# A change to a kernel

A Trainium2 kernel in raw Bass. Each change is traced through the code before it is run; then its result is given, and at the end why.

## The inputs

The reference program's inputs, by name, type and shape:

~~~text
x: float32 [16, 128, 256]
ctx_1024: float32 [16, 128, 256]
fside_BxS2_0: float32 [16, 128]
g_xattn: float32 [1]
g_ffn: float32 [1]
L0_xattn_Wq: float32 [256, 256]
L0_xattn_bq: float32 [256]
L0_xattn_Wk: float32 [256, 256]
L0_xattn_bk: float32 [256]
L0_xattn_Wv: float32 [256, 256]
L0_xattn_bv: float32 [256]
L0_xattn_Wo: float32 [256, 256]
L0_xattn_bo: float32 [256]
L0_xattn_alpha_pos: float32 [16]
L0_xattn_alpha_neg: float32 [16]
L0_xattn_gamma: float32 []
L0_xattn_delta: float32 []
L0_ffn_gate_w: float32 [256, 8]
L0_ffn_gate_b: float32 [8]
L0_ffn_w1: float32 [8, 256, 1024]
L0_ffn_b1: float32 [8, 1024]
L0_ffn_w2: float32 [8, 1024, 256]
L0_ffn_b2: float32 [8, 256]
L0_ffn_ws1: float32 [256, 1024]
L0_ffn_bs1: float32 [1024]
L0_ffn_ws2: float32 [1024, 256]
L0_ffn_bs2: float32 [256]
~~~

## The kernel

This version passes the check below. Parts that the changes do not touch are left out, as marked.

~~~python
import concourse.bass as bass
from concourse import mybir
from contextlib import ExitStack
P = 128
B, T, D = 16, 128, 256
H, HD = 16, 16
E, HID = 8, 1024
N = B * T
DC = D // P
HC = HID // P
R = 4
HR = H // R
STEPS = B * R
PAIRS = B // 2
TOPK = 2
TR = 256
TH = TR // P
TILES = N * TOPK // TR + E - 1
GROUPS = N // 512
CLAMP = 0.2
EPS = 1e-5
ROW = D + 2
WS = 2 * 2 * DC * HID
W1H, W1L, W2H, W2L = (k * DC * HID for k in range(4))
EARLY = 4
PIECES = 4 * (1 + E)
# ... lines 27 to 32 stand in the diff
C_TOK = C_IOTA + E
C_PAD = C_TOK + B
C_TILE = C_PAD + TH
C_N = C_TILE + TILES
K_BQ, K_BK, K_BV, K_FR = 0, DC, 2 * DC, 3 * DC
K_BS1 = K_FR + B
K_B1 = K_BS1 + HC
K_GW = K_B1 + E * HC
K_N = K_GW + DC * E
# ... lines 42 to 45 left out
V_N = V_BS2 + D
def head(r, j):
    return 8 * (j // 2) + 2 * r + j % 2
def build(nc, x, ctxT, frac, wproj, consts, cols, rows, b2, wts, xs_dram, out):
    fp32, bf16 = mybir.dt.float32, mybir.dt.bfloat16
    i32, u32 = mybir.dt.int32, mybir.dt.uint32
    ALU, ACT, AX = mybir.AluOpType, mybir.ActivationFunctionType, mybir.AxisListType
    with ExitStack() as ctx:
        def sb(name, shape, dt=fp32):
            return ctx.enter_context(nc.sbuf_tensor(name, shape, dt))
        def sem(name):
            return ctx.enter_context(nc.semaphore(name))
        W = sb("W", [P, (1 + E) * WS], bf16)
        xres = sb("xres", [P, B * D])
        xT2 = sb("xT2", [P, 2 * DC * N], bf16)
        stage = sb("stage", [P, 2 * HID])
        hbuf = sb("hbuf", [P, DEEP, 512])
        hsplit = sb("hsplit", [P, DEEP, 2, 512], bf16)
        b2hl = sb("b2hl", [P, E * D], bf16)
        cst = sb("cst", [P, C_N])
        col = sb("col", [P, K_N])
        row = sb("row", [P, V_N])
# ... lines 68 to 98 left out
        wp = under(4 * DC * D)
# ... lines 100 to 109 left out
        st6 = pt("st6", [P, B, 6])
        mv1 = pt("mv1", [P, B, 2])
        mv2 = pt("mv2", [P, B, 2])
        rstd1 = pt("rstd1", [P, B])
        rstd2 = pt("rstd2", [P, B])
# ... lines 115 to 121 left out
        bqs = pt("bqs", [P, DC])
        bkm = pt("bkm", [P, 2, DC])
# ... lines 124 to 129 stand in the diff
        ix8 = ix8f.bitcast(u32)
        oh, ca = [oh0, oh1], [ca0, ca1]
        rank = under(2 * B * E).rearrange("p (k b e) -> p k b e", k=2, e=E)
        tcmp = under(TILES * E).rearrange("p (j e) -> p j e", e=E)
        selm = under(B * E, bf16).rearrange("p (b e) -> p b e", e=E)
        pay = under(4 * TOPK * ROW).rearrange("p (n k d) -> p n k d", n=4, k=TOPK)
        ixf = pt("ixf", [P, B, TOPK])
        wt = pt("wt", [P, B, TOPK])
# ... lines 138 to 141 left out
        posu = pt("posu", [P, TOPK, B], u32)
        place = pt("place", [P, 4, TOPK], u32)
        te_i = pt("te_i", [P, E], i32)
        te = [pt(f"te{k}", [P, E]) for k in range(3)]
        tef = pt("tef", [P, TILES])
        tei = pt("tei", [P, TILES], i32)
        b1t = pt("b1t", [P, 2, HC])
        idu = pt("idu", [P, 2, TH], u32)
# ... lines 150 to 156 stand in the diff
        pad_ready, pad_written = sem("pad_ready"), sem("pad_written")
        setup_act, setup_dve, setup_pool = sem("setup_act"), sem("setup_dve"), sem("setup_pool")
        ln1_stat, ln1_rstd = sem("ln1_stat"), sem("ln1_rstd")
        b2_done, converted = sem("b2_done"), sem("converted")
        xh_ready, xhT_ps, xhT_ready = sem("xh_ready"), sem("xhT_ps"), sem("xhT_ready")
        q_ps, q_ready, k_ps, k_ready = sem("q_ps"), sem("q_ready"), sem("k_ps"), sem("k_ready")
        v_ps, v_ready, pb_parts = sem("v_ps"), sem("v_ready"), sem("pb_parts")
        d_ready, pb_ready, xb_ready = sem("d_ready"), sem("pb_ready"), sem("xb_ready")
        s_ps, biased, scored, probs = sem("s_ps"), sem("biased"), sem("scored"), sem("probs")
        pt_ps, pt_hi, pt_lo, pv = sem("pt_ps"), sem("pt_hi"), sem("pt_lo"), sem("pv")
        o_ready, oT_ps, oT_ready, y_ps, x1_ready = (sem("o_ready"), sem("oT_ps"), sem("oT_ready"),
                                                    sem("y_ps"), sem("x1_ready"))
        dve_own, pool_own = sem("dve_own"), sem("pool_own")
        ln2_stat, ln2_rstd = sem("ln2_stat"), sem("ln2_rstd")
        xh2_ready, x2T_ps, x2_hi, x2_lo, gate_ps, gated = (sem("xh2_ready"), sem("x2T_ps"), sem("x2_hi"),
                                                         sem("x2_lo"), sem("gate_ps"), sem("gated"))
        wd_ready, we_ready, sel_ready, rank_ps, routed = (sem("wd_ready"), sem("we_ready"), sem("sel_ready"),
                                                        sem("rank_ps"), sem("routed"))
        pay_ready = sem("pay_ready")
        dispatched = [sem(f"dispatched{k}") for k in range(4)]
        su_ps, sg_ready, sd_used, acc_ready = sem("su_ps"), sem("sg_ready"), sem("sd_used"), sem("acc_ready")
        sh_ready = [sem("sh_pool"), sem("sh_dve")]
# ... lines 179 to 186 left out
        vh_done, rs_done, st_done, sh_hi, h_hi, acc_half = (sem("vh_done"), sem("rs_done"), sem("st_done"),
# ... lines 188 to 197 left out
        def wait_alone(eng, name, s, value):
            if name not in passed:
                passed[name] = sem(f"passed_{name}")
            eng.wait_ge(s, value)
            eng.sem_inc(passed[name], 1)
        def tiles(eng, body):
            body(0, 0, 2)
            body(1, 1, 2)
            with eng.Fori(1, TILES // 2 - 1) as i:
                body(2 * i, 0, 2)
# ... lines 208 to 213 stand in the diff
            return (R - len(MIXED)) * b + sum(k not in MIXED for k in range(r + 1))
        def scores_read(eng, b, r):
            if r in MIXED:
                eng.wait_ge(scored, R * b + r + 1)
# ... lines 218 to 225 stand in the diff
            return i * 2 * DC * HID + k * HID
        def first(b, n=1):
            return isinstance(b, int) and b < n
        block = ctx.enter_context(nc.Block())
        @block.sync
        def _(sp):
# ... lines 232 to 242 stand in the diff
                    sp.wait_ge(d_ready, b - 1)
# ... lines 244 to 279 stand in the diff
            def load_tile(j, par):
                if not first(j, 2):
                    sp.wait_ge(xsT_ps, j - 1)
                sp.dma_start(xs[par].rearrange("p (t d) -> p t d", d=D),
                             xs_dram[bass.ds(j * TR, TR), 0:D].rearrange("(t p) d -> p t d", p=P)).then_inc(xs_in[par], 16)
# ... lines 285 to 294 stand in the diff
        @block.gpsimd
        def _(pool):
            own = [0]
            def link(ins):
                own[0] += 1
                ins.then_inc(pool_own, 1)
                pool.wait_ge(pool_own, own[0])
            def inverse_deviation(rstd, mv, lo, hi):
                link(nc.gpsimd.tensor_scalar(rstd[:, lo:hi], mv[:, lo:hi, 1], EPS, None, ALU.add))
                return nc.gpsimd.tensor_tensor(rstd[:, lo:hi], rstd[:, lo:hi], mhalf[:, lo:hi], ALU.pow)
            nc.gpsimd.memset(mhalf[:], -0.5).then_inc(pool_own, 1)
            nc.gpsimd.memset(padt, 0.0).then_inc(pool_own, 1)
# ... lines 307 to 318 left out
            def seq(b, par):
# ... lines 320 to 332 left out
                for r in range(R):
                    if not first(b):
                        pool.wait_ge(scored, R * b + r - 3)
                    if r in MIXED:
                        nc.gpsimd.tensor_tensor(by_head(pb[r]), over_heads(dpos), over_keys(apd, r), ALU.mult).then_inc(pb_parts, 1)
                        wait_alone(pool, "pool", dneg_done, b + 1)
                        nc.gpsimd.tensor_tensor(by_head(pbn), over_heads(dneg[par]), over_keys(and_, r), ALU.mult).then_inc(pb_parts, 1)
                        pool.wait_ge(pb_parts, 2 * (len(MIXED) * b + MIXED.index(r) + 1))
                        nc.gpsimd.tensor_tensor(pb[r], pb[r], pbn, ALU.add).then_inc(pb_ready, 1)
                    else:
                        nc.gpsimd.tensor_tensor(by_head(pb[r]), over_heads(dpos), over_keys(apd, r), ALU.mult).then_inc(pb_ready, 1)
                pool.wait_ge(xh_ready, b + 1)
                xb = xres[:, bass.ds(b * D, D)]
                nc.gpsimd.tensor_tensor(xb, xb, bo_t, ALU.add).then_inc(xb_ready, 1)
            def piece_low(i, k):
                hi = W[:, bass.ds(piece_at(i, k), HID)]
                lo = W[:, bass.ds(piece_at(i, k) + DC * HID, HID)]
                pool.wait_ge(conv_hi, 2 * i + k + 1)
# ... lines 351 to 380 stand in the diff
                for k in range(TOPK):
# ... lines 382 to 387 stand in the diff
            for g in range(GROUPS):
                pool.wait_ge(out_written[g], 16)
            def add_tile(j, par):
                wait_alone(pool, "pool", y_ready, j + 1)
                for t in range(TH):
                    if t > 0:
                        wait_alone(pool, "pool", added[t - 1], 16 * (j + 1))
                    elif not first(j):
                        wait_alone(pool, "pool", added[TH - 1], 16 * j)
# ... lines 397 to 408 left out
        def _(act):
# ... lines 410 to 438 left out
            def high(n, k, wait_free):
                act.wait_ge(pt_ps, n + 1)
                if wait_free:
                    act.wait_ge(pv, n - 1)
                nc.scalar.activation(pth[k], psT[k][:], ACT.Copy).then_inc(pt_hi, 1)
# ... lines 444 to 450 left out
            def move_oT(b):
                act.wait_ge(oT_ps, b + 1)
                if not first(b):
                    act.wait_ge(y_ps, b)
                for c in range(DC):
                    ins = nc.scalar.activation(oT[:, c * T:(c + 1) * T], psM[:, c * T:(c + 1) * T], ACT.Identity,
                                               bias=col[:, K_BV + c:K_BV + c + 1])
                ins.then_inc(oT_ready, 1)
            def piece_high(i, k):
                act.wait_ge(ld_st[k], 16 * i + 16)
                nc.scalar.activation(W[:, bass.ds(piece_at(i, k), HID)], stage[:, k * HID:(k + 1) * HID], ACT.Copy).then_inc(conv_hi, 1)
            def seq(b, par):
                for r in range(R):
                    n = R * b + r
# ... lines 465 to 470 stand in the diff
                    if r == 1 and within(b + 1):
                        move_q(b + 1, 1 - par)
                    if r == 3 and within(b + 2):
# ... lines 474 to 481 stand in the diff
            move_k(0, 0, 1)
            move_xhT(0)
            move_q(0, 0)
# ... lines 485 to 500 stand in the diff
                if m >= DEEP:
# ... lines 502 to 517 stand in the diff
                    act.wait_ge(up_ps, 4 * (j - 1))
                nc.scalar.activation(xsT[par][:, 0:DC * TR], bank[6 + par][:, 0:DC * TR], ACT.Copy).then_inc(xs_hi, 1)
            def gelu_tile(j, par):
                act.wait_ge(b1_ready, j + 1)
                for q in range(4):
# ... lines 523 to 525 left out
                    for c in range(2):
                        ins = nc.scalar.activation(hbuf[:, q % 2, c * TR:(c + 1) * TR], bank[q][:, c * TR:(c + 1) * TR],
# ... lines 528 to 544 stand in the diff
            own = [0]
            def link(ins):
                own[0] += 1
                ins.then_inc(dve_own, 1)
                dve.wait_ge(dve_own, own[0])
            def stats1(b):
                if b % 4 == 0:
                    dve.wait_ge(ld_x[b // 4], 16)
# ... lines 553 to 560 stand in the diff
                                        ALU.subtract, ALU.mult).then_inc(xh_ready, 1)
            def values(b, par):
# ... lines 563 to 567 left out
                nc.vector.tensor_tensor(vl[par], psVY[:, 0:D], vh[par], ALU.subtract).then_inc(v_ready, 1)
# ... lines 569 to 604 left out
            def output(b, par):
                dve.wait_ge(pv, R * b + R)
                if not first(b):
                    dve.wait_ge(oT_ps, b)
                nc.vector.reciprocal(rs[:], sm[:, par, :]).then_inc(rs_done, 1)
                dve.wait_ge(rs_done, b + 1)
                for c in range(DC):
                    ins = nc.vector.tensor_tensor(
                        on[:, c * P:(c + 1) * P].rearrange("p (r e d) -> p r e d", r=R, e=2),
                        psO[:, c * P:(c + 1) * P].rearrange("p (r e d) -> p r e d", r=R, e=2),
                        rs[:].rearrange("p (r c e o) -> p c r e o", r=R, c=DC, o=1)[:, c].to_broadcast([P, R, 2, HD]),
                        ALU.mult)
                ins.then_inc(o_ready, 1)
            def residual(b):
                dve.wait_ge(y_ps, b + 1)
                dve.wait_ge(xb_ready, b + 1)
                xb = xres[:, bass.ds(b * D, D)]
# ... lines 622 to 627 stand in the diff
                    least(b, r, par)
# ... lines 629 to 635 left out
                    if r == 1 and not first(b):
                        output(b - 1, 1 - par)
                    if r == 2 and not first(b, 2):
# ... lines 639 to 651 stand in the diff
                        t[:, HR * r:HR * (r + 1)].rearrange("p (c e) -> p c e", e=2),
# ... lines 653 to 688 stand in the diff
                                                  rstd2[:, bass.ds(b, 1)], ALU.subtract, ALU.mult)
                ins.then_inc(xh2_ready, 1)
            def low2(i, k):
# ... lines 692 to 707 stand in the diff
            for b in range(B):
                ins = nc.vector.max(mx8[:, b, :], lg[:, b, :])
            link(ins)
            for b in range(B):
                ins = nc.vector.max_index(ix8[:, b, :], mx8[:, b, :], lg[:, b, :])
            link(ins)
            nc.vector.tensor_tensor(ed[:], mx8[:, :, 1], mx8[:, :, 0], ALU.subtract).then_inc(wd_ready, 1)
# ... lines 715 to 761 left out
            def payload(b):
                if b >= 4:
                    dve.wait_ge(dispatched[b % 4], 16 * TOPK * (b // 4))
                nc.vector.tensor_copy(place[:, b % 4, :], posu[:, :, b])
                for k in range(TOPK):
                    nc.vector.tensor_scalar(pay[:, b % 4, k, 0:D], xres[:, b * D:(b + 1) * D], mv2[:, b:b + 1, 0],
                                            rstd2[:, b:b + 1], ALU.subtract, ALU.mult)
                nc.vector.tensor_copy(pay[:, b % 4, :, D:ROW], wid[:, b]).then_inc(pay_ready, 1)
            def accumulate(g):
                dve.wait_ge(pay_ready, 4 * (g + 1))
                dve.wait_ge(sd_used, HC * (g + 1))
                for t in range(2):
                    xb = xres[:, (4 * g + 2 * t) * D:(4 * g + 2 * t + 2) * D]
                    ins = nc.vector.scalar_tensor_tensor(xb, bank[2 + 2 * (g % 2) + t][:], tgf[:, 0:1], xb, ALU.mult, ALU.add)
                ins.then_inc(acc_half, 1)
                dve.wait_ge(acc_half, g + 1)
                dve.wait_ge(setup_pool, 1)
                xb = xres[:, 4 * g * D:4 * (g + 1) * D].rearrange("p (t d) -> p t d", d=D)
# ... lines 780 to 804 stand in the diff
                    dve.wait_ge(g_ready, 4 * (j - 1))
                nc.vector.tensor_copy(b1t[:, par, :], col[:, bass.ds(K_B1 + e * HC, HC)]).then_inc(b1_ready, 1)
            def low_tile(j, par):
# ... lines 808 to 810 left out
                nc.vector.tensor_tensor(xsT[par][:, DC * TR:2 * DC * TR], bank[6 + par][:, 0:DC * TR], xsT[par][:, 0:DC * TR],
                                        ALU.subtract).then_inc(xs_lo, 1)
            def split_tile(j, par):
                for q in range(4):
# ... lines 815 to 817 left out
                    hi = hs[par][:, 2 * q * TR:2 * (q + 1) * TR]
                    lo = hs[par][:, (HC + 2 * q) * TR:(HC + 2 * q + 2) * TR]
# ... lines 820 to 831 left out
            def body(j, par, more):
                if more:
                    bias_tile(j + 1, 1 - par)
                split_tile(j, par)
                if more == 2:
                    low_tile(j + 2, par)
                if not first(j):
                    weigh(j - 1, 1 - par)
# ... lines 840 to 845 stand in the diff
            weigh(TILES - 1, (TILES - 1) % 2)
        @block.tensor
        def _(pe):
# ... lines 849 to 877 left out
            def project_v(b, par):
                if not first(b, 3):
                    pe.wait_ge(x1_ready, b - 2)
                if not first(b):
                    pe.wait_ge(v_ready, b)
                for c in range(DC):
                    ins = mm(psVY[:, 0:D], cT[par][:, c * T:(c + 1) * T], wproj_at(2, c), c == 0, c == DC - 1)
                ins.then_inc(v_ps, 1)
# ... lines 886 to 919 left out
            def turn_o(b):
                pe.wait_ge(o_ready, b + 1)
                pe.wait_ge(xhT_ready, b + 3 if within(b + 2) else B)
                for c in range(DC):
                    ins = nc.tensor.transpose(psM[:, c * T:(c + 1) * T], on[:, c * P:(c + 1) * P], ident)
                ins.then_inc(oT_ps, 1)
            def project_o(b):
                pe.wait_ge(oT_ready, b + 1)
                pe.wait_ge(v_ready, b + 3 if within(b + 2) else B)
                if not first(b):
                    pe.wait_ge(x1_ready, b)
                for c in range(DC):
                    ins = mm(psVY[:, D:2 * D], oT[:, c * T:(c + 1) * T], wproj_at(3, c), c == 0, c == DC - 1)
                ins.then_inc(y_ps, 1)
            def seq(b, par):
                for r in range(R):
# ... lines 936 to 946 left out
                    if r == 1 and not first(b, 2):
                        project_o(b - 2)
                    if r == 2 and not first(b):
                        turn_o(b - 1)
# ... lines 951 to 953 left out
                        turn_xh(b + 2)
# ... lines 955 to 982 stand in the diff
                pe.wait_ge(x2_lo, i + 1)
                for s in range(2):
                    b = 2 * i + s
                    for c in range(DC):
                        for p in range(4):
# ... lines 988 to 1002 stand in the diff
                return W[:, bass.ds(base + (W2L if part else W2H) + j * D, D)]
            def shared_up(m):
                g, j = m // HC, m % HC
# ... lines 1006 to 1029 left out
            def turn_tile(j, par):
                pe.wait_ge(xs_in[par], 16 * (j // 2) + 16 if isinstance(j, int) else 8 * (j - par) + 16)
                if not first(j, 2):
                    pe.wait_ge(xs_lo, j - 1)
                for t in range(TH):
                    for c in range(DC):
                        ins = nc.tensor.transpose(bank[6 + par][:, (c * TH + t) * P:(c * TH + t + 1) * P],
                                                  xs[par][:, (t * DC + c) * P:(t * DC + c + 1) * P], ident)
                ins.then_inc(xsT_ps, 1)
            pe.wait_ge(converted, 4)
            shared_up(0)
            shared_up(1)
# ... lines 1042 to 1048 stand in the diff
                    mm(bank[4][:, B * E:2 * B * E], oneb[:], sel, True, True).then_inc(rank_ps, 1)
                if m == HC * GROUPS - 2:
                    turn_tile(0, 0)
                if m == HC * GROUPS - 1:
                    pe.wait_ge(sg_ready, HC * GROUPS)
# ... lines 1054 to 1074 left out
            def down_tile(j, par):
# ... lines 1076 to 1078 left out
                else:
                    pe.wait_ge(acc_half, GROUPS)
# ... lines 1081 to 1083 left out
                for c in range(HC):
                    if c % 2 == 0:
                        pe.wait_ge(h_ready, 4 * j + c // 2 + 1)
                    for hpart, wpart in ((0, 0), (1, 0), (0, 1)):
                        for t in range(TH):
                            at = (hpart * HC + c) * TR + t * P
                            ins = mm(y[t], hs[par][:, at:at + P], w_down(base, wpart, c),
# ... lines 1091 to 1103 stand in the diff
            down_tile(TILES - 1, (TILES - 1) % 2)
def kernel(**inputs):
# ... lines 1106 to 1116 left out
    wproj = np.stack([a(f"L0_xattn_W{k}").T for k in "qkvo"])
    p = np.arange(P)
    consts = np.concatenate([
# ... lines 1120 to 1122 left out
        np.tile(np.arange(TILES), (P, 1))], axis=1).astype(f)
    cols = np.concatenate([
# ... lines 1125 to 1128 left out
    rows = np.concatenate([
        a("L0_xattn_alpha_pos"), a("L0_xattn_alpha_neg"), a("L0_xattn_gamma").reshape(1),
        a("L0_xattn_delta").reshape(1), a("g_xattn").reshape(1), a("g_ffn").reshape(1),
        a("L0_ffn_gate_b"), a("L0_xattn_bo"), a("L0_ffn_bs2")])[None]
    b2 = a("L0_ffn_b2").reshape(1, E * D)
# ... lines 1134 to 1142 left out
    xs_dram = nc.dram_tensor("xs_dram", (TILES * TR, ROW), mybir.dt.float32).ap()
# ... lines 1144 to 1147 left out
~~~

## The check

Each version is built for the chip and then run in the instruction-level simulator with its race detector on. The run must end, and the outputs must be finite and agree with the reference within bounds. A version can fail by a data race, a semaphore race, a deadlock, NaN or inf, wrong values, a read of memory that it has not written, or a refusal by the build. The simulator fills memory that was never written with NaN and refuses most reads of bytes that still belong to an earlier tile.

## Change 1, to the kernel above

~~~diff
--- before.py
+++ after.py
@@ -27,6 +27,12 @@
 NOW = 4 * EARLY
 MIXED = (1,)
 DEEP = 3
+PIECE_AFTER_CHUNK = (0, 1, 3, 4, 6, 7)
+PIECE_AFTER_ROWS = (1, 4, 7, 10, 13, 15)
+PIECE_BY_ROWS = (10, 13, 16, 18, 21, 24)
+LAST_PIECES = (28, 30)
+ROWS_WITH_CHUNK = (2, 3, 5, 6, 7, 8, 9, 10, 11, 12, 13, 15)
+POOL_SPLITS = HC
 C_ID, C_UP = 0, P
 C_EVEN, C_ODD, C_R0, C_R1, C_R01 = (2 * P + k for k in range(5))
 C_IOTA = 2 * P + 5
@@ -124,6 +130,7 @@
         apd = pt("apd", [P, H])
         and_ = pt("and_", [P, H])
         bs2t = row[:, V_BS2:V_BS2 + D]
+        b2f = W[:, (E - 1) * WS:(E - 1) * WS + 2 * E * D].bitcast(fp32)
         top = [E * WS]
         lg, mx8, ix8f, oh0, oh1, ca0, ca1, offs = (
             under(B * E).rearrange("p (b e) -> p b e", e=E) for k in range(8))
@@ -150,7 +157,8 @@
         padt = hbuf[:].rearrange("p a n -> p (a n)")[:, 0:TH * ROW].rearrange("p (k d) -> p k d", k=TH)
         bank = [ctx.enter_context(nc.psum_tensor(f"bank{k}", [P, 512], fp32)) for k in range(8)]
         psS, psT, psQK, psO, psM, psVY = bank[0:2], bank[2:4], bank[4], bank[5], bank[6], bank[7]
-        ld_par, ld_wp, ld_b2 = sem("ld_par"), sem("ld_wp"), sem("ld_b2")
+        ld_par, ld_b2 = sem("ld_par"), sem("ld_b2")
+        ld_wp = [sem(f"ld_wp{k}") for k in range(4)]
         ld_x = [sem(f"ld_x{k}") for k in range(4)]
         ld_ctx = [sem(f"ld_ctx{k}") for k in range(2)]
         ld_st = [sem(f"ld_st{k}") for k in range(2)]
@@ -208,6 +216,7 @@
                 body(2 * i + 1, 1, 2)
             for j in range(TILES - 3, TILES):
                 body(j, j % 2, min(2, TILES - 1 - j))
+        LN2 = ((0, B - 4), (B - 4, B))
         def within(b):
             return not isinstance(b, int) or b < B
         def biased_through(b, r):
@@ -218,8 +227,10 @@
             else:
                 eng.wait_ge(biased, biased_through(b, r))
         def split_ready(eng, m):
-            half = m // (HC * GROUPS // 2)
-            eng.wait_ge(sh_ready[half], m - half * (HC * GROUPS // 2) + 1)
+            if m < POOL_SPLITS:
+                eng.wait_ge(sh_ready[0], m + 1)
+            else:
+                eng.wait_ge(sh_ready[1], m - POOL_SPLITS + 1)
         def after(b, r, k):
             return b + (r + k) // R, (r + k) % R
         def piece_at(i, k):
@@ -232,11 +243,9 @@
             def load_x(k):
                 sp.dma_start(xres[:, k * 4 * D:(k + 1) * 4 * D].rearrange("p (b d) -> p b d", d=D),
                              x[4 * k:4 * k + 4].rearrange("b p d -> p b d")).then_inc(ld_x[k], 16)
-            load_x(0)
-            sp.dma_start(cst[:], consts).then_inc(ld_par, 16)
-            sp.dma_start(col[:], cols).then_inc(ld_par, 16)
-            sp.dma_start(row[:], rows.to_broadcast([P, V_N])).then_inc(ld_par, 16)
-            sp.dma_start(wp.rearrange("p (k d) -> p k d", d=D), wproj.rearrange("k (c p) d -> p (k c) d", p=P)).then_inc(ld_wp, 16)
+            def load_proj(k):
+                sp.dma_start(wp[:, k * DC * D:(k + 1) * DC * D].rearrange("p (c d) -> p c d", d=D),
+                             wproj[k].rearrange("(c p) d -> p c d", p=P)).then_inc(ld_wp[k], 16)
             def load_seq(b, par):
                 if not first(b, 2):
                     sp.wait_ge(v_ps, b - 1)
@@ -244,36 +253,49 @@
                 sp.dma_start(cT[par].rearrange("p (c t) -> p c t", c=DC),
                              ctxT[:, :, bass.ds(b * T, T)].rearrange("c p t -> p c t")).then_inc(ld_ctx[par], 16)
                 sp.dma_start(fr[par], frac[:, bass.ds(b * T, T)].to_broadcast([P, T])).then_inc(ld_ctx[par], 16)
+            load_x(0)
+            sp.dma_start(cst[:], consts).then_inc(ld_par, 16)
             load_seq(0, 0)
+            load_proj(1)
+            sp.dma_start(col[:], cols).then_inc(ld_par, 16)
+            sp.dma_start(row[:], rows.to_broadcast([P, V_N])).then_inc(ld_par, 16)
+            load_proj(2)
+            load_proj(0)
             load_seq(1, 1)
-            for k in range(1, 4):
-                load_x(k)
-            sp.dma_start(stage[:], b2.to_broadcast([P, E * D])).then_inc(ld_b2, 16)
-            sp.wait_ge(pad_ready, 1)
-            for k in range(TH):
-                sp.dma_start(xs_dram.rearrange("(j k p) d -> k p j d", k=TH, p=P)[k],
-                             padt[:, k:k + 1, :].to_broadcast([P, TILES, ROW])).then_inc(pad_written, 16)
-                sp.dma_start(out[N + k * P:N + (k + 1) * P, :], padt[:, 0, 0:D]).then_inc(pad_written, 16)
+            load_x(1)
+            load_proj(3)
+            load_x(2)
+            load_x(3)
             def load_piece(i, k):
                 if not first(i):
                     sp.wait_ge(converted, 2 * i + k - 1)
                 sp.dma_start(stage[:, k * HID:(k + 1) * HID], wts[bass.ds((2 * i + k) * P, P), :]).then_inc(ld_st[k], 16)
-            sp.wait_ge(b2_done, 1)
             load_piece(0, 0)
             load_piece(0, 1)
             with sp.Fori(1, PAIRS) as i:
                 for k in range(2):
                     load_seq(2 * i + k, k)
                     load_piece(i, k)
-            with sp.Fori(NOW // 2, PIECES // 2 - 1) as i:
+            sp.wait_ge(pad_ready, 1)
+            for k in range(TH):
+                sp.dma_start(xs_dram.rearrange("(j k p) d -> k p j d", k=TH, p=P)[k],
+                             padt[:, k:k + 1, :].to_broadcast([P, TILES, ROW])).then_inc(pad_written, 16)
+                sp.dma_start(out[N + k * P:N + (k + 1) * P, :], padt[:, 0, 0:D]).then_inc(pad_written, 16)
+            load_piece(NOW // 2, 0)
+            load_piece(NOW // 2, 1)
+            sp.wait_ge(x1_ready, B)
+            load_piece(NOW // 2 + 1, 0)
+            load_piece(NOW // 2 + 1, 1)
+            sp.dma_start(b2f, b2.to_broadcast([P, E * D])).then_inc(ld_b2, 16)
+            with sp.Fori(NOW // 2 + 2, PIECES // 2 - 1) as i:
                 load_piece(i, 0)
                 load_piece(i, 1)
             def store_group(g):
                 sp.wait_ge(acc_ready, g + 1)
                 sp.dma_start(out[g * 512:(g + 1) * 512, :].rearrange("(t p) d -> p t d", p=P),
                              xres[:, g * GD:(g + 1) * GD].rearrange("p (t d) -> p t d", d=D)).then_inc(out_written[g], 16)
-            for g in range(GROUPS - 1):
-                store_group(g)
+            store_group(0)
+            store_group(1)
             for k in range(4):
                 sp.wait_ge(dispatched[k], 16 * TOPK * B // 4)
             sp.wait_ge(out_written[0], 16)
@@ -285,10 +307,13 @@
             load_tile(0, 0)
             load_tile(1, 1)
             sp.dma_start(meta[:], xs_dram.rearrange("(j p) d -> p j d", p=P)[:, :, D:ROW]).then_inc(meta_in, 16)
-            store_group(GROUPS - 1)
             load_piece(PIECES // 2 - 1, 0)
+            store_group(2)
+            load_tile(2, 0)
             load_piece(PIECES // 2 - 1, 1)
-            with sp.Fori(1, TILES // 2) as i:
+            load_tile(3, 1)
+            store_group(3)
+            with sp.Fori(2, TILES // 2) as i:
                 load_tile(2 * i, 0)
                 load_tile(2 * i + 1, 1)
             load_tile(TILES - 1, 0)
@@ -351,30 +376,32 @@
                 nc.gpsimd.tensor_tensor(lo, stage[:, k * HID:(k + 1) * HID], hi, ALU.subtract).then_inc(converted, 1)
             pool.wait_ge(setup_act, 2)
             link(nc.gpsimd.tensor_scalar(bo_t, row[:, V_BO:V_BO + D], tgx[:, 0:1], None, ALU.mult))
-            pool.wait_ge(setup_dve, 1)
+            pool.wait_ge(setup_dve, 2)
             seq(0, 0)
+            seq(1, 1)
             pool.wait_ge(ln1_stat, B)
             inverse_deviation(rstd1, mv1, 4, B).then_inc(ln1_rstd, 1)
             piece_low(0, 0)
-            seq(1, 1)
             nc.gpsimd.tensor_scalar(bs2t, row[:, V_BS2:V_BS2 + D], tgf[:, 0:1], None, ALU.mult).then_inc(setup_pool, 1)
-            piece_low(0, 1)
             with pool.Fori(1, PAIRS) as i:
-                for k in range(2):
-                    seq(2 * i + k, k)
-                    piece_low(i, k)
-            pool.wait_ge(ln2_stat, B)
-            inverse_deviation(rstd2, mv2, 0, B).then_inc(ln2_rstd, 1)
-            with pool.Fori(NOW // 2, NOW // 2 + 4) as i:
-                for k in range(2):
-                    piece_low(i, k)
-            for m in range(HC * GROUPS // 2):
+                seq(2 * i, 0)
+                piece_low(i - 1, 1)
+                seq(2 * i + 1, 1)
+                piece_low(i, 0)
+            for lo, hi in LN2:
+                pool.wait_ge(ln2_stat, hi)
+                inverse_deviation(rstd2, mv2, lo, hi).then_inc(ln2_rstd, 1)
+                if lo == 0:
+                    piece_low(PAIRS - 1, 1)
+            for m in range(NOW, NOW + 4):
+                piece_low(m // 2, m % 2)
+            for m in range(POOL_SPLITS):
                 pool.wait_ge(sh_hi, m + 1)
                 nc.gpsimd.tensor_tensor(hsplit[:, m % DEEP, 1, :], hbuf[:, m % DEEP, :], hsplit[:, m % DEEP, 0, :],
                                         ALU.subtract).then_inc(sh_ready[0], 1)
-                if m % 4 == 3:
-                    for k in range(2):
-                        piece_low(NOW // 2 + 4 + m // 4, k)
+                if m in PIECE_AFTER_CHUNK:
+                    q = NOW + 4 + PIECE_AFTER_CHUNK.index(m)
+                    piece_low(q // 2, q % 2)
             pool.wait_ge(pad_written, 32 * TH)
             for b in range(B):
                 pool.wait_ge(pay_ready, b + 1)
@@ -382,6 +409,9 @@
                     nc.gpsimd.indirect_dma_start(
                         xs_dram, bass.IndirectOffsetOnAxis(place[:, b % 4, k:k + 1], axis=0),
                         pay[:, b % 4, k, :], None).then_inc(dispatched[b % 4], 16)
+                if b in PIECE_AFTER_ROWS:
+                    q = PIECES - 10 + PIECE_AFTER_ROWS.index(b)
+                    piece_low(q // 2, q % 2)
             for i in range(PIECES // 2 - 2, PIECES // 2):
                 for k in range(2):
                     piece_low(i, k)
@@ -465,6 +495,8 @@
                     if r == 0 and not first(b, 2):
                         act.wait_ge(o_ready, b - 1)
                     exps(n, r, par)
+                    if not (first(b) and r == 0):
+                        high(n - 1, (r - 1) % 2, not (first(b) and r < 3))
                     if r == 0 and within(b + 1):
                         move_k(b + 1, 1 - par, 1)
                         move_xhT(b + 1)
@@ -474,8 +506,6 @@
                         move_k(b + 2, par, 0)
                     if r == 3 and not first(b):
                         move_oT(b - 1)
-                    if not (first(b) and r == 0):
-                        high(n - 1, (r - 1) % 2, not (first(b) and r < 3))
                     if r == 2:
                         piece_high(b // 2 if isinstance(b, int) else (b - par) // 2, par)
             move_k(0, 0, 0)
@@ -485,16 +515,19 @@
             move_k(1, 1, 0)
             pairs(act, seq)
             high(STEPS - 1, 1, True)
-            move_oT(B - 1)
             def high2(i, k):
                 act.wait_ge(x2T_ps, i + 1)
                 nc.scalar.activation(xT2[:, 0:DC * N].rearrange("p (c n) -> p c n", c=DC)[:, :, bass.ds(i * 2 * T, 2 * T)],
-                                     bank[6 + k][:].rearrange("p (c t) -> p c t", c=DC), ACT.Copy).then_inc(x2_hi, 1)
-            act.wait_ge(x1_ready, B)
-            with act.Fori(0, PAIRS // 2) as i:
-                for k in range(2):
-                    piece_high(NOW // 2 + i, k)
-                    high2(2 * i + k, k)
+                                     bank[k][:].rearrange("p (c t) -> p c t", c=DC), ACT.Copy).then_inc(x2_hi, 1)
+            for i in range(PAIRS):
+                if i == 2:
+                    move_oT(B - 1)
+                high2(i, i % 3)
+                if i == 4:
+                    act.wait_ge(x1_ready, B)
+                if i >= 4:
+                    m = NOW + i - 4
+                    piece_high(m // 2, m % 2)
             for m in range(HC * GROUPS):
                 c = m % HC
                 act.wait_ge(su_ps, m + 1)
@@ -502,16 +535,26 @@
                     split_ready(act, m - DEEP)
                 nc.scalar.activation(hbuf[:, m % DEEP, :], bank[(0, 1, 7)[m % DEEP]][:], ACT.Gelu,
                                      bias=col[:, K_BS1 + c:K_BS1 + c + 1]).then_inc(sg_ready, 1)
-                if m == 4:
+                if m == 3:
                     act.wait_ge(wd_ready, 1)
                     nc.scalar.activation(ed[:], ed[:], ACT.Exp).then_inc(we_ready, 1)
                 act.wait_ge(sg_ready, m + 1)
                 if m >= DEEP:
                     act.wait_ge(sd_used, m - DEEP + 1)
                 nc.scalar.activation(hsplit[:, m % DEEP, 0, :], hbuf[:, m % DEEP, :], ACT.Copy).then_inc(sh_hi, 1)
-                if m < HC * GROUPS // 2 and m % 4 == 3:
-                    for k in range(2):
-                        piece_high(NOW // 2 + 4 + m // 4, k)
+                if m in PIECE_AFTER_CHUNK:
+                    q = NOW + 4 + PIECE_AFTER_CHUNK.index(m)
+                    piece_high(q // 2, q % 2)
+                if m in LAST_PIECES:
+                    if m == LAST_PIECES[0]:
+                        for k in range(4):
+                            act.wait_ge(dispatched[k], 16 * TOPK * B // 4)
+                    piece_high(PIECES // 2 - 2, LAST_PIECES.index(m))
+                if m in PIECE_BY_ROWS:
+                    q = PIECES - 10 + PIECE_BY_ROWS.index(m)
+                    if q >= 4 * (E - 1):
+                        act.wait_ge(b2_done, 1)
+                    piece_high(q // 2, q % 2)
             def high_tile(j, par):
                 act.wait_ge(xsT_ps, j + 1)
                 if not first(j, 2):
@@ -528,17 +571,14 @@
                                                    ACT.Gelu, bias=b1t[:, par, 2 * q + c:2 * q + c + 1])
                     ins.then_inc(g_ready, 1)
             def body(j, par, more):
-                if first(j, 2):
-                    for k in range(2):
-                        piece_high(PIECES // 2 - 2 + j, k)
                 gelu_tile(j, par)
                 if more == 2:
                     high_tile(j + 2, par)
             act.wait_ge(out_written[2], 16)
             high_tile(0, 0)
             high_tile(1, 1)
-            for k in range(4):
-                act.wait_ge(dispatched[k], 16 * TOPK * B // 4)
+            piece_high(PIECES // 2 - 1, 0)
+            piece_high(PIECES // 2 - 1, 1)
             tiles(act, body)
         @block.vector
         def _(dve):
@@ -553,8 +593,8 @@
                 link(nc.vector.bn_stats(st6[:, b, :], xres[:, b * D:(b + 1) * D]))
                 nc.vector.bn_aggr(mv1[:, b, :], st6[:, b, :]).then_inc(ln1_stat, 1)
             def norm1(b):
-                if isinstance(b, int) and b < 3:
-                    dve.wait_ge(ln1_rstd, 1 if b < 2 else 2)
+                if isinstance(b, int) and b < 4:
+                    dve.wait_ge(ln1_rstd, 1 if b < 3 else 2)
                 if not first(b):
                     dve.wait_ge(xhT_ps, b)
                 nc.vector.tensor_scalar(xh, xres[:, bass.ds(b * D, D)], mv1[:, bass.ds(b, 1), 0], rstd1[:, bass.ds(b, 1)],
@@ -622,6 +662,10 @@
                 nc.vector.scalar_tensor_tensor(xb, psVY[:, D:2 * D], tgx[:, 0:1], xb, ALU.mult, ALU.add).then_inc(x1_ready, 1)
                 wait_alone(dve, "dve", x1_ready, b + 1)
                 nc.vector.bn_stats(st6[:, bass.ds(b, 1), :].rearrange("p b k -> p (b k)"), xb).then_inc(st_done, 1)
+            def aggregate2(lo, hi):
+                dve.wait_ge(st_done, hi)
+                for b in range(lo, hi):
+                    nc.vector.bn_aggr(mv2[:, b, :], st6[:, b, :]).then_inc(ln2_stat, 1)
             def seq(b, par):
                 for r in range(R):
                     n = R * b + r
@@ -639,13 +683,20 @@
                         residual(b - 2)
                     if r == 3 and within(b + 2):
                         norm1(b + 2)
+                    if isinstance(b, int) and b == B - 1 and r == 0:
+                        aggregate2(*LN2[0])
+                    if first(b):
+                        for k in range(4 + 3 * r, 7 + 3 * r):
+                            stats1(k)
             for b in range(4):
                 stats1(b)
             dve.wait_ge(ld_par, 48)
             link(nc.vector.tensor_scalar(gs[:], row[:, V_GAMMA:V_GAMMA + 1], -(HD ** -0.5), None, ALU.mult))
             link(nc.vector.tensor_scalar(bqs[:], col[:, K_BQ:K_BQ + DC], gs[:, 0:1], None, ALU.mult))
             for e in range(2):
-                link(nc.vector.tensor_scalar(bkm[:, e, :], col[:, K_BK:K_BK + DC], cst[:, C_EVEN + e:C_EVEN + e + 1], None, ALU.mult))
+                ins = nc.vector.tensor_scalar(bkm[:, e, :], col[:, K_BK:K_BK + DC], cst[:, C_EVEN + e:C_EVEN + e + 1], None, ALU.mult)
+            ins.then_inc(setup_dve, 1)
+            norm1(0)
             for t, v in ((apd, V_AP), (and_, V_AN)):
                 for r in range(R):
                     ins = nc.vector.tensor_scalar(
@@ -653,36 +704,24 @@
                         row[:, v:v + H].rearrange("p (c r e) -> p r c e", c=DC, r=R)[:, r],
                         row[:, V_DELTA:V_DELTA + 1], -1.0, ALU.mult, ALU.mult)
             ins.then_inc(setup_dve, 1)
-            norm1(0)
             norm1(1)
-            for b in range(4, B):
-                stats1(b)
             bias(0, 0, 0)
-            dve.wait_ge(ld_b2, 16)
-            link(nc.vector.tensor_copy(b2hl[:], stage[:]))
-            link(nc.vector.tensor_tensor(stage[:], stage[:], b2hl[:], ALU.subtract))
-            link(nc.vector.tensor_scalar(b2hl[:], b2hl[:], cst[:, C_R0:C_R0 + 1], None, ALU.mult))
-            nc.vector.scalar_tensor_tensor(b2hl[:], stage[:], cst[:, C_R1:C_R1 + 1], b2hl[:], ALU.mult, ALU.add).then_inc(b2_done, 1)
             pairs(dve, seq)
             low(STEPS - 2, 0, True)
             low(STEPS - 1, 1, True)
-            residual(B - 2)
-            output(B - 1, 1)
             gw = col[:, K_GW:K_GW + DC * E].rearrange("p (c e) -> p c e", c=DC)
             link(nc.vector.tensor_copy(gwhl[:, 0], gw))
             link(nc.vector.tensor_tensor(gwhl[:, 1], gw, gwhl[:, 0], ALU.subtract))
             nc.vector.tensor_copy(upb[:], cst[:, C_UP:C_UP + P])
             nc.vector.memset(oneb[:], 1.0)
             nc.vector.tensor_copy(selb[:], cst[:, C_R01:C_R01 + 1].to_broadcast([P, P]))
-            residual(B - 1)
-            dve.wait_ge(st_done, B)
-            for b in range(B):
-                nc.vector.bn_aggr(mv2[:, b, :], st6[:, b, :]).then_inc(ln2_stat, 1)
             dve.wait_ge(ln2_rstd, 1)
             dve.wait_ge(pad_written, 32 * TH)
             def norm2(i, k):
-                if not first(i, 2):
-                    dve.wait_ge(x2T_ps, i - 1)
+                if i >= 3:
+                    dve.wait_ge(x2T_ps, i - 2)
+                if 2 * i == LN2[1][0]:
+                    dve.wait_ge(ln2_rstd, 2)
                 for s in range(2):
                     b = 2 * i + s
                     ins = nc.vector.tensor_scalar(hbuf[:, k, s * D:(s + 1) * D], xres[:, bass.ds(b * D, D)], mv2[:, bass.ds(b, 1), 0],
@@ -692,16 +731,21 @@
                 dve.wait_ge(x2_hi, i + 1)
                 xT = xT2[:, :].rearrange("p (k c n) -> p k c n", k=2, c=DC)
                 nc.vector.tensor_tensor(xT[:, 1, :, bass.ds(i * 2 * T, 2 * T)],
-                                        bank[6 + k][:].rearrange("p (c t) -> p c t", c=DC),
+                                        bank[k][:].rearrange("p (c t) -> p c t", c=DC),
                                         xT[:, 0, :, bass.ds(i * 2 * T, 2 * T)], ALU.subtract).then_inc(x2_lo, 1)
-            norm2(0, 0)
-            norm2(1, 1)
-            with dve.Fori(1, PAIRS // 2) as i:
-                for k in range(2):
-                    low2(2 * i + k - 2, k)
-                    norm2(2 * i + k, k)
-            low2(PAIRS - 2, 0)
-            low2(PAIRS - 1, 1)
+            for i in range(PAIRS):
+                norm2(i, i % 3)
+                if i == 1:
+                    residual(B - 2)
+                if i == 2:
+                    output(B - 1, 1)
+                if i >= 2:
+                    low2(i - 2, (i - 2) % 3)
+                if i == 3:
+                    residual(B - 1)
+                    aggregate2(*LN2[1])
+            low2(PAIRS - 2, (PAIRS - 2) % 3)
+            low2(PAIRS - 1, (PAIRS - 1) % 3)
             dve.wait_ge(gate_ps, B)
             link(nc.vector.tensor_tensor(lg, bank[5][:, 0:B * E].rearrange("p (b e) -> p b e", e=E),
                                          row[:, V_GB:V_GB + E].rearrange("p (o e) -> p o e", o=1).to_broadcast([P, B, E]), ALU.add))
@@ -780,25 +824,39 @@
                 nc.vector.tensor_tensor(xb, xb, bs2t.rearrange("p (o d) -> p o d", o=1).to_broadcast([P, 4, D]), ALU.add).then_inc(acc_ready, 1)
             for b in range(4):
                 payload(b)
-            link(nc.vector.tensor_tensor(
-                tcmp, cst[:, C_TILE:C_TILE + TILES].rearrange("p (j o) -> p j o", o=1).to_broadcast([P, TILES, E]),
-                ends[:].rearrange("p (o e) -> p o e", o=1).to_broadcast([P, TILES, E]), ALU.is_ge))
-            link(nc.vector.tensor_reduce(tef[:], tcmp, AX.X, ALU.add))
-            nc.vector.tensor_scalar(tei[:], tef[:], float(E - 1), None, ALU.min).then_inc(routed, 1)
-            accumulate(0)
-            more = {0: (4, 5), 1: (6,), 2: (7,), 3: (8, 9), 4: (10,), 5: (11,), 6: (12,), 7: (13,), 8: (14,), 9: (15,)}
-            for c in range(HC * GROUPS // 2):
-                m = HC * GROUPS // 2 + c
+            def tile_table():
+                link(nc.vector.tensor_tensor(
+                    tcmp, cst[:, C_TILE:C_TILE + TILES].rearrange("p (j o) -> p j o", o=1).to_broadcast([P, TILES, E]),
+                    ends[:].rearrange("p (o e) -> p o e", o=1).to_broadcast([P, TILES, E]), ALU.is_ge))
+                link(nc.vector.tensor_reduce(tef[:], tcmp, AX.X, ALU.add))
+                nc.vector.tensor_scalar(tei[:], tef[:], float(E - 1), None, ALU.min).then_inc(routed, 1)
+            def b2_step(k):
+                half = slice((k % 2) * E * D // 2, (k % 2 + 1) * E * D // 2)
+                if k == 0:
+                    dve.wait_ge(ld_b2, 16)
+                    link(nc.vector.tensor_copy(b2hl[:], b2f))
+                elif k in (1, 2):
+                    link(nc.vector.tensor_tensor(b2f[:, half], b2f[:, half], b2hl[:, half], ALU.subtract))
+                elif k == 3:
+                    link(nc.vector.tensor_scalar(b2hl[:], b2hl[:], cst[:, C_R0:C_R0 + 1], None, ALU.mult))
+                else:
+                    ins = nc.vector.scalar_tensor_tensor(b2hl[:, half], b2f[:, half], cst[:, C_R1:C_R1 + 1], b2hl[:, half],
+                                                         ALU.mult, ALU.add)
+                    if k == 5:
+                        ins.then_inc(b2_done, 1)
+            for c in range(HC * GROUPS - POOL_SPLITS):
+                m = POOL_SPLITS + c
                 dve.wait_ge(sh_hi, m + 1)
                 nc.vector.tensor_tensor(hsplit[:, m % DEEP, 1, :], hbuf[:, m % DEEP, :], hsplit[:, m % DEEP, 0, :],
                                         ALU.subtract).then_inc(sh_ready[1], 1)
-                for b in more.get(c, ()):
-                    payload(b)
-                if c == 2:
-                    accumulate(1)
-                if c == HC:
-                    accumulate(2)
-            accumulate(3)
+                if c in ROWS_WITH_CHUNK:
+                    payload(4 + ROWS_WITH_CHUNK.index(c))
+                if c == 0:
+                    tile_table()
+                if 2 <= c < 8:
+                    b2_step(c - 2)
+                if m % HC == 1:
+                    accumulate(m // HC - 1)
             def bias_tile(j, par):
                 e = dve.value_load(tei[0:1, bass.ds(j, 1)], min_val=0, max_val=E - 1)
                 if not first(j, 2):
@@ -840,6 +898,7 @@
             bias_tile(0, 0)
             low_tile(0, 0)
             low_tile(1, 1)
+            accumulate(3)
             dve.wait_ge(meta_in, 16)
             dve.wait_ge(out_written[1], 16)
             tiles(dve, body)
@@ -955,28 +1014,28 @@
                     if r == 3 and within(b + 1):
                         project_v(b + 1, 1 - par)
             pe.wait_ge(ld_par, 48)
-            pe.wait_ge(ld_wp, 16)
+            pe.wait_ge(ld_wp[1], 16)
             project_k(0, 0)
+            pe.wait_ge(ld_wp[2], 16)
+            project_v(0, 0)
             turn_xh(0)
-            project_v(0, 0)
+            pe.wait_ge(ld_wp[0], 16)
             project_q(0)
             turn_xh(1)
             project_k(1, 1)
             scores(0, 0, 0)
             scores(0, 1, 0)
+            pe.wait_ge(ld_wp[3], 16)
             pairs(pe, seq)
             weigh_values(B - 1, 2, 1)
             weigh_values(B - 1, 3, 1)
-            project_o(B - 2)
-            turn_o(B - 1)
-            project_o(B - 1)
             def turn2(i, k):
                 pe.wait_ge(xh2_ready, i + 1)
-                if not first(i, 2):
-                    pe.wait_ge(x2_lo, i - 1)
+                if i >= 3:
+                    pe.wait_ge(x2_lo, i - 2)
                 for c in range(DC):
                     for s in range(2):
-                        ins = nc.tensor.transpose(bank[6 + k][:, (c * 2 + s) * T:(c * 2 + s + 1) * T],
+                        ins = nc.tensor.transpose(bank[k][:, (c * 2 + s) * T:(c * 2 + s + 1) * T],
                                                   hbuf[:, k, s * D + c * P:s * D + (c + 1) * P], ident)
                 ins.then_inc(x2T_ps, 1)
             def gate(i):
@@ -988,15 +1047,18 @@
                             ins = mm(bank[5][:, bass.ds(b * E, E)], xT2[:, bass.ds((p % 2) * DC * N + c * N + b * T, T)],
                                      gwhl[:, p // 2, c, :], c == 0 and p == 0, c == DC - 1 and p == 3)
                     ins.then_inc(gate_ps, 1)
-            pe.wait_ge(x1_ready, B)
-            turn2(0, 0)
-            turn2(1, 1)
-            with pe.Fori(1, PAIRS // 2) as i:
-                for k in range(2):
-                    turn2(2 * i + k, k)
-                    gate(2 * i + k - 2)
-            gate(PAIRS - 2)
-            gate(PAIRS - 1)
+            for i in range(PAIRS):
+                if i == 2:
+                    turn_o(B - 1)
+                if i == 3:
+                    project_o(B - 1)
+                turn2(i, i % 3)
+                if i == 1:
+                    project_o(B - 2)
+                if i >= 3:
+                    gate(i - 3)
+            for i in range(PAIRS - 3, PAIRS):
+                gate(i)
             def w_up(base, part, c, j):
                 return W[:, bass.ds(base + (W1L if part else W1H) + c * HID + j * P, P)]
             def w_down(base, part, j):
@@ -1042,7 +1104,7 @@
             for m in range(HC * GROUPS):
                 if m + 2 < HC * GROUPS:
                     shared_up(m + 2)
-                if m == 3:
+                if m == 1:
                     pe.wait_ge(sel_ready, 1)
                     sel = selm.rearrange("p b e -> p (b e)")
                     mm(bank[4][:, 0:B * E], upb[:], sel, True, True)
@@ -1091,13 +1153,13 @@
                                      False, c == HC - 1 and wpart == 1, skip_group_check=True)
                 ins.then_inc(down_ps, 1)
             def body(j, par, more):
-                if isinstance(j, int) and j == 1:
-                    pe.wait_ge(converted, 4 * (1 + E))
                 up_tile(j, par)
                 if more == 2:
                     turn_tile(j + 2, par)
                 if not first(j):
                     down_tile(j - 1, 1 - par)
+                if isinstance(j, int) and j == 1:
+                    pe.wait_ge(converted, 4 * (1 + E))
             pe.wait_ge(converted, 4 * E)
             pe.wait_ge(b2_done, 1)
             tiles(pe, body)
~~~

### Trace

1. Hunks in order.
- New constants and `b2f`, an fp32 view of `W` at `(E-1)*WS`.
- `ld_wp` becomes four semaphores. `LN2 = ((0,12),(12,16))`. `split_ready` splits at `POOL_SPLITS = 8`.
- SP: initial loads reordered, pad stores moved after the attention loop, b2 loaded into `b2f`, tiles 2 and 3 and `store_group(2)`/`(3)` interleaved with the last pieces.
- Pool: `piece_low` schedule, two-part `rstd2`, 8 splits, pieces among the dispatch rows.
- ACT: `high` earlier in `seq`, `high2` on banks 0-2, new `piece_high` places.
- DVE: `stats1` inside `seq(0)`, `setup_dve` raised twice, `aggregate2`, tail merged into `norm2`, `b2_step`, 24 splits, `accumulate(3)` later.
- PE: waits per projection, tail merged into `turn2`, rank at m=1, `converted` wait after tile 1.

2. Do the three piece sequences agree? PIECES=36, NOW=16.
- Pool: 0, then (i-1,1),(i,0) for i=1..7 gives 1..14, then 15, 16..19, six after chunks 20..25, six after rows 26..31, then 32..35.
- ACT: 0..15 in `seq`, 16..19 at i=4..7, 20..25, 26..31, 32 and 33 at m=28 and 30, then 34, 35.
- SP loads in the same order. `converted >= 2i+k-1` frees exactly the stage half used two pieces earlier. They agree.

3. Can the attention loop lock? `load_piece(i,0)` needs `converted` 2i-1, which is piece 2i-2, now behind Pool `seq(2i-1)`. That needs `scored` up to 4(2i-1), steps of sequence 2i-2, whose inputs were loaded earlier; `load_seq(2i)` is issued before the wait. `load_piece(i,1)` needs piece 2i-1, behind `seq(2i)` and `scored` 8i, after `load_seq(2i+1)`. No cycle in the printed lines.
- ACT `high(n-1)` now precedes the moves. Of the work on the probabilities, only `weigh_values` remains on PE after the loop, so probabilities of n-1 are transposed within step n-1. Lines 936-946 are left out, but no printed wait makes that depend on ACT's moves of step n.

4. Start-up.
- Does `norm1(2)` have its rstd? Pool's second `inverse_deviation` starts at 4, so the first increment covers 0..3; `norm1(3)` waits 2. The second needs `ln1_stat` 16. `range(4+3*r, 7+3*r)` gives 4..15 within DVE `seq(0)`, and Pool `seq(1)` needs only `scored` 4 and `xh_ready` 2. DVE reaches `norm1(3)` only in `seq(1)`.
- Pool adds `bo_t` to `xres` of sequences 0 and 1 before that wait; their statistics precede `xh_ready`. Sequence 2 follows `ln1_stat` 16.
- `setup_dve` 1 follows `bkm` and 2 follows `apd`/`and_`; Pool now waits 2. ACT's own wait is left out.
- `ld_wp[1]`, `[2]`, `[0]`, `[3]` each precede their first projection, and the `wp` slices keep the (k c) order.

5. Banks 0-2 in the second transpose. Could `turn2(0)` hit live scores in bank 0, or `turn2(2)` live probabilities in bank 2? PE waits `xh2_ready`; DVE raises it after `low(STEPS-1, 1, True)`, which stands behind the last reads. Reuse: `turn2(3)` waits `x2_lo` 1, and `norm2(3)` waits `x2T_ps` 1. Correct for three slots.
- Bank 5 is psO. Does `gate(0)` overwrite it before `output(15)`? PE waits `x2_lo` 1, and DVE runs `output(B-1, 1)` before `low2(0, 0)`. Closed.

6. Tail order.
- PE: turn2(0), turn2(1), project_o(14), turn_o(15), turn2(2), project_o(15), turn2(3), gate(0).
- DVE: norm2(0), norm2(1), residual(14), norm2(2), output(15), low2(0), norm2(3), low2(1), residual(15), aggregate2(12,16).
- ACT: high2(0), high2(1), move_oT(15), high2(2).
- `turn_o(15)` needs `o_ready` 16, and output needs from PE only `oT_ps` 15 and `pv` 64. `project_o(15)` needs `move_oT(15)`, which needs `y_ps` 15 from project_o(14). It flows. `norm2(6)` waits `ln2_rstd` 2, fed by `aggregate2` at i=3.
- `high2(0)` now writes `xT2` before `x1_ready` 16. `xT2` is its own allocation; views in left-out lines cannot be judged.

7. Does `b2f` collide? `(E-1)*WS` = 57344; it spans 4096 bf16, exactly i=14, pieces 28 and 29. The later scratch starts from `top = [E*WS]` = 65536. The direction of `under` is left out, but the old kernel converted i=14 and 15 before dispatch ended and held pieces 32..35 until `dispatched`, so the scratch lies in the last slot (about 7184 of 8192 elements). The DMA follows `x1_ready` 16. Piece 28 waits `b2_done`, since 28 >= 4*(E-1). `b2_step` 0..5 runs at c=2..7, with links between dependent steps.

8. Shared phase.
- PE at m=1 has issued `shared_up(3)` before waiting `sel_ready`; ACT's exp at m=3 needs `su_ps` 4 and split 0. It fits.
- Rows: payload 4 (m=10) needs row 0; payload 6 (m=13) needs row 2, behind piece 26, ACT m=10; payload 8 (m=15) needs row 4; payload 12 (m=19) needs row 8, behind piece 28, ACT m=16, which waits `b2_done` from m=15. Payload 15 (m=23) needs row 11, behind piece 29 at m=18. Pieces 30 and 31 follow at ACT m=21 and 24.
- Accumulates at m=9, 17, 25 have 4, at least 8, and 16 payloads written.
- Pieces 32 and 33 overwrite scratch only after all `dispatched` reach 128; Pool's `pay_ready` puts `tile_table` before that.

9. End. `store_group(2)` needs m=25 and piece 32, and precedes ACT's `out_written[2]`. `load_tile(2, 0)` needs `xsT_ps` 1, from PE m=30. `accumulate(3)` needs `low_tile(1)`, hence `high_tile(1)`; SP has already stored group 2. No cycle.
- `up_tile(1)` now runs with `converted` 32, without expert 7. Can tile 1 be expert 7? Experts 0..6 would then fill at most one tile, 256 pairs, and expert 7 at most 2048, short of 4096. Impossible; the wait precedes tile 2.

10. No fault was found. The riskiest access is `b2f` inside `W`, closed by `act.wait_ge(b2_done, 1)` and `sp.wait_ge(x1_ready, B)`. Left-out aliases leave some doubt. The forecast is a pass.

Verdict before the run: it passes the check (chance of passing: 79 in 100).

### Result

The version passed the check.

## Why change 1 passed

A near version deadlocked:

~~~text
DeadlockException: Deadlock detected!
simulate(): machine quiescent with 19 timeline(s) still parked — deadlock:
  core 0 I-1626: parked on SemWait { wait: SyncWait { sync_type: semaphore, id: 120, ant_name: Some("ln1_rstd"), wait_mode: sem_ge_imm, wait_value: Some(2), wait_reg: None }, receive_overhead_ns: 11 }
  core 0 I-256: parked on SemWait { wait: SyncWait { sync_type: semaphore, id: 119, ant_name: Some("ln1_stat"), wait_mode: sem_ge_imm, wait_value: Some(16), wait_reg: None }, receive_overhead_ns: 35 }
[cut]
~~~

From that version to this one (the hunks that bear on the fault; 17 others are left out):

~~~diff
--- before.py
+++ after.py
@@ -581,6 +594,6 @@
                 nc.vector.bn_aggr(mv1[:, b, :], st6[:, b, :]).then_inc(ln1_stat, 1)
             def norm1(b):
-                if isinstance(b, int) and b < 3:
-                    dve.wait_ge(ln1_rstd, 1 if b < 2 else 2)
+                if isinstance(b, int) and b < 4:
+                    dve.wait_ge(ln1_rstd, 1 if b < 3 else 2)
                 if not first(b):
                     dve.wait_ge(xhT_ps, b)
@@ -667,4 +684,6 @@
                     if r == 3 and within(b + 2):
                         norm1(b + 2)
+                    if isinstance(b, int) and b == B - 1 and r == 0:
+                        aggregate2(*LN2[0])
                     if first(b):
                         for k in range(4 + 3 * r, 7 + 3 * r):
~~~

The easiest place to break was the move of `stats1(4)` to `stats1(15)` into `seq(0)` on DVE. Its loop, `range(4 + 3 * r, 7 + 3 * r)`, stands after `norm1(b + 2)` in step r. When `norm1(2)` is reached at r=3, only 4 + 9 = 13 statistics have been issued. Pool raises `ln1_rstd` to 2 only after `pool.wait_ge(ln1_stat, B)`, which is 16.

This version keeps `norm1(2)` off that second increment: `if isinstance(b, int) and b < 4: dve.wait_ge(ln1_rstd, 1 if b < 3 else 2)`. The second deviation covers `rstd1` from 4 on, so the first, whose call is left out, must cover 0 to 3. `norm1(3)` is the first to wait for 2, and it runs in `seq(1)`, after all 16 statistics.

The near version had `b < 3` and `1 if b < 2 else 2`, so `norm1(2)` waited for 2 with three statistics queued behind it on the same engine. The message shows both ends: I-1626 parked on `ln1_rstd` at 2 and I-256 on `ln1_stat` at 16. It names no lines, but these are the printed waits with those values. In the kernel before the change every statistic preceded `pairs(dve, seq)`, which protected the same wait. The rule comes from the code's in-order waits and from the message.

The trace in hindsight. The forecast was right. Step 4 decided it: first increment for 0..3, `norm1(3)` waiting 2, statistics 4..15 finished in `seq(0)`. It did not count the 13 present at `norm1(2)`.

False in step 4: "Pool `seq(1)` needs only `scored` 4 and `xh_ready` 2". The printed body also waits `wait_alone(pool, "pool", dneg_done, b + 1)`, value 2, and more lines of `seq` are left out.

The other counts recompute correctly, including 57344 and 4096 for `b2f`, 7184 scratch elements, and payload 15 at m=23.

Steps 3, 6 and 7 leaned on left-out lines: the transposes' place in PE `seq`, the `xT2` views and the direction of `under`. The pass settles, for the simulator, that none of these caused a fault; nothing ran on a chip.

To carry over. When a producer's instructions are moved into a loop beside a consumer on the same engine, count how many have been issued at the consumer's wait, and check that the other engine's increment does not need the ones still queued behind it.
